# A change to a kernel

A Trainium2 kernel in raw Bass. Each change is traced through the code before it is run; then its result is given, and at the end why.

## The inputs

From the reference program:

~~~python
kernel_name = 'mk_decoder_postln_d1_seqx_r4_14c534'
~~~

The reference program's inputs, by name, type and shape:

~~~text
x: float32 [4, 512, 256]
ctx_1024: float32 [4, 512, 256]
L0_attn_Wq: float32 [256, 128]
L0_attn_Wk: float32 [256, 128]
L0_attn_Wg1: float32 [256, 16]
L0_attn_Wg2: float32 [16, 128]
L0_attn_Wv: float32 [256, 256]
L0_attn_Wg: float32 [256, 256]
L0_attn_bg: float32 [256]
L0_attn_Wo: float32 [256, 256]
L0_xattn_W_q: float32 [256, 256]
L0_xattn_W_k: float32 [256, 256]
L0_xattn_W_v: float32 [256, 256]
L0_xattn_W_o: float32 [256, 256]
L0_xattn_b_o: float32 [256]
L0_ffn_W_r: float32 [256, 256]
L0_ffn_W_k: float32 [256, 256]
L0_ffn_W_v: float32 [256, 256]
L0_ffn_mu_r: float32 [256]
L0_ffn_mu_k: float32 [256]
~~~

## The kernel

This version passes the check below. Parts that the changes do not touch are left out, as marked.

~~~python
from contextlib import ExitStack
import concourse.bass as bass
from concourse import mybir
ALU = mybir.AluOpType
ACT = mybir.ActivationFunctionType
F32 = mybir.dt.float32
BF16 = mybir.dt.bfloat16
AX = mybir.AxisListType
P = 128
B, S, D = 4, 512, 256
H = 16
DK, DV = 8, 16
HD = 16
ND = D // P
NT = S // P
NG = H // 4
EPS = 1e-5
LAG = 5
SLOTS_K = [0, 0, 1, 1, 0, 2]
SLOTS_Q = [0, 1, 0, 1, 2, 0]
NS = 16 * len(SLOTS_K)
NR = NS + 3
STEPS = range(-2, B + 2)
def stages(s):
    return [x if 0 <= x < B else None for x in (s + 2, s + 1, s, s - 1, s - 2)]
SIDE_USES = {
# ... lines 27 to 35 left out
def gate_slot(r):
    return 10 if r >= 2 else 9
def scan_slot(s):
    return 5 if s == -1 else 8
def scan_bank(s, name):
    if name[0] == "o":
        return 7 if s < 0 else 0
    return 5 + int(name[2:]) % 2 if s < 0 else 2
MAXIMA = {}
for _which, _slot, _quarters, _heads in (("b", 0, 10 * NT, range(LAG, H)), ("o", 10, 5 * NT, range(LAG))):
    _tiles = [(_h, _i) for _h in _heads for _i in range(NT)]
# ... lines 47 to 49 left out
PARTS = {(2, 3): ("b", 1), (6, 2): ("b", 2), (10, 1): ("b", 3), (14, 0): ("o", 0)}
ROWS = {(3, 2): ("b", 1), (6, 3): ("b", 2), (10, 3): ("b", 3), (14, 3): ("o", 0)}
def number_uses():
    uses, signals, at = {}, {}, {}
    def use(name, batch, bank):
        if batch is None:
            return
        uses[bank] = uses.get(bank, 0) + 1
        if name not in ("o0", "o1"):
            signals[bank] = signals.get(bank, 0) + 1
        at[name, batch] = (bank, uses[bank], signals.get(bank, 0))
    for s in STEPS:
        stage = dict(zip("robfe", stages(s)))
        r = stage["r"]
        for n in range(H):
            for i in range(NT):
                slot = n - scan_slot(s)
                if 0 <= slot < DV // 2 and i % 2 == 0:
                    name = f"vb{2 * slot + i // 2}"
                    use(name, stage["r"], scan_bank(s, name))
                if (slot, i) in ((1, 1), (5, 1)):
                    use(f"o{slot // 4}", stage["r"], scan_bank(s, "o"))
                if r is not None and n == gate_slot(r) and i % 2 == 1:
# ... lines 73 to 85 left out
USES = number_uses()
BANK = {name: use[0] for (name, _), use in USES.items()}
FIRST = 1
def count(per, b, n):
    return b * per + (n + FIRST)
def build(nc, t):
    ctx = ExitStack()
    with ctx:
        def sb(name, shape, dt=F32):
            return ctx.enter_context(nc.sbuf_tensor(name, shape, dt))
        counting = []
        def sem(name):
            counting.append(ctx.enter_context(nc.semaphore(name)))
            return counting[-1]
        banks = [ctx.enter_context(nc.psum_tensor(f"bank{i}", [P, 512], F32)) for i in range(8)]
        full = [sem(f"bank{i}_full") for i in range(8)]
        free = [sem(f"bank{i}_free") for i in range(8)]
        wq = sb("wq", [P, ND, P])
        wk = sb("wk", [P, ND, P])
        wg1 = sb("wg1", [P, ND, 16])
        wg2 = sb("wg2", [16, P])
        wv = sb("wv", [P, ND, D])
        wg = sb("wg", [P, ND, D])
# ... lines 109 to 118 left out
        mur = sb("mur", [P, ND])
        muk = sb("muk", [P, ND])
        hsel = sb("hsel", [P, 2, 32])
        vsel = sb("vsel", [3 * H, P], BF16)
        mavg = sb("mavg", [P, P])
        ident = sb("ident", [P, P])
        identb = sb("identb", [P, P], BF16)
        vsel32 = sb("vsel32", [3 * H, P])
        eps = sb("eps", [P, 1])
        one = sb("one", [P, 1])
        mhalf = sb("mhalf", [P, NT])
# ... lines 130 to 133 left out
        qT = sb("qT", [P, S])
        kT = sb("kT", [P, S])
        kg1 = sb("kg1", [16, S])
        VB = sb("VB", [3 * H, DV, S], BF16)
        kz = sb("kz", [P, 3, S])
        ab = sb("ab", [P, 3, S])
        U = sb("U", [P, 2, S])
        St = sb("St", [P, 2, S])
        Pq = sb("Pq", [P, 2, S])
# ... lines 143 to 148 left out
        full32 = sb("full32", [P, ND, S])
        parts = sb("parts", [P, 3, ND, S], BF16)
        cT = sb("cT", [P, ND, S])
        KS = sb("KS", [NR, H, S], BF16)
        QS = sb("QS", [NR, H, S], BF16)
        Vs = sb("Vs", [P, NT, H, 32])
        MX = sb("MX", [P, H * NT])
        MR = sb("MR", [P, 2, 16])
        MP = sb("MP", [P, 8, 16], BF16)
        mrow = sb("mrow", [48, P], BF16)
        PT = sb("PT", [P, 2, NT, S])
        den = sb("den", [P, S])
        OT = sb("OT", [P, NG, S])
# ... lines 162 to 172 left out
        w_in = ctx.enter_context(nc.semaphore("w_in"))
        w2_in = ctx.enter_context(nc.semaphore("w2_in"))
        cst = ctx.enter_context(nc.semaphore("cst"))
        ks_set = ctx.enter_context(nc.semaphore("ks_set"))
        xT_in = sem("xT_in"); xt_in = sem("xt_in"); cT_in = sem("cT_in")
        v_hi = sem("v_hi"); v_r1 = sem("v_r1"); v_mid = sem("v_mid"); v_lo = sem("v_lo")
        v_in = sem("v_in")
        kz_abs = sem("kz_abs"); kz_exp = sem("kz_exp"); kz_ln = sem("kz_ln")
        kz_ls = sem("kz_ls"); decay = sem("decay")
        z_abs = sem("z_abs"); z_exp = sem("z_exp"); z_ln = sem("z_ln"); z_ls = sem("z_ls"); z_sig = sem("z_sig")
        gate_z = sem("gate_z")
        s_done = sem("s_done"); p_done = sem("p_done"); r_done = sem("r_done")
# ... lines 185 to 196 left out
        x2_done = sem("x2_done"); mix_p = sem("mix_p"); mix_done = sem("mix_done")
        r_abs = sem("r_abs"); r_exp = sem("r_exp"); r_ln = sem("r_ln"); r_ls = sem("r_ls"); r_sig = sem("r_sig")
        ka2 = sem("ka2"); f_mul = sem("f_mul"); x3_done = sem("x3_done"); o_out = sem("o_out")
        loads = [(wv, "wv"), (wg1, "wg1"), (wg2, "wg2"), (vsel32, "vsel"), (wq, "wq"), (wk, "wk"), (wg, "wg"),
                 (bg, "bg"), (ident, "ident"), (mur, "mur"), (muk, "muk"), (hsel, "hsel"), (mavg, "mavg")]
        loads2 = [(xwk, "xwk"), (wo, "wo"), (xwq, "xwq"), (xwv, "xwv"), (xwo, "xwo"),
                  (fwr, "fwr"), (fwk, "fwk"), (fwv, "fwv")]
        W_ALL = 16 * len(loads)
        W2_ALL = 16 * (len(loads2) + 1)
        CST = 9
        out_v = t["out"].rearrange("b (t p) d -> b p t d", p=P)
        xtok_v = t["x"].rearrange("b (t p) d -> b p t d", p=P)
        def full_of(name, b):
            bank, _, signal = USES.get((name, b), (0, 0, 0))
            return full[bank], signal + FIRST
        def free_for(name, b):
            bank, use, _ = USES[name, b]
            return free[bank], use - 1 + FIRST
        def read(name, b):
            bank, use, _ = USES[name, b]
            return free[bank], use + FIRST
        def bank_of(name, b):
            return BANK[name] if b is None else USES[name, b][0]
        def filled(name, b=None):
            return full[bank_of(name, b)]
        def emptied(name, b=None):
            return free[bank_of(name, b)]
        def bank(name, b=None):
            return banks[bank_of(name, b)]
        def tokens(name):
            return bank(name)[:, :].rearrange("p (t n) -> p t n", t=2)
        block = ctx.enter_context(nc.Block())
        @block.sync
        def _(sp):
            sp.dma_start(xT[:, :, :], t["xT"][0]).then_inc(xT_in, 16)
# ... lines 232 to 240 left out
            def keys_in(b, g):
                sp.wait_ge(ks_set, 3)
                sp.wait_ge(K_out, count(48, b, 48))
                sp.wait_ge(*full_of(f"s{4 * g + 3}.2", b - 1))
                sp.wait_ge(*full_of(f"s{4 * g + 3}.3", b - 1))
                for s, part in enumerate(SLOTS_K):
                    heads = t["k_parts"][b, part, g // 2].rearrange("(h d) n -> d h n", d=HD)
                    sp.dma_start(KS[HD * s:HD * s + HD, 4 * g:4 * g + 4, :],
                                 heads[:, 4 * (g % 2):4 * (g % 2) + 4, :]).then_inc(K_in[g], 16)
            def queries_in(b, g):
                sp.wait_ge(Q_out, count(48, b, 48))
                sp.wait_ge(*full_of(f"s{4 * g + 3}.2", b - 1))
                sp.wait_ge(*full_of(f"s{4 * g + 3}.3", b - 1))
                for s, part in enumerate(SLOTS_Q):
                    heads = t["q_parts"][b, part, g // 2].rearrange("(h d) n -> d h n", d=HD)
                    sp.dma_start(QS[HD * s:HD * s + HD, 4 * g:4 * g + 4, :],
                                 heads[:, 4 * (g % 2):4 * (g % 2) + 4, :]).then_inc(Q_in[g], 16)
            for s in STEPS:
# ... lines 259 to 266 left out
                    sp.wait_ge(x3_done, count(NT, e, NT))
                    sp.dma_start(out_v[e], y3[:, :, :]).then_inc(o_out, 16)
                if r is not None:
                    sp.wait_ge(*full_of(f"vb{DV - 1}", r - 1))
                    sp.wait_ge(*full_of(f"vb{DV - 2}", r - 1))
                    for p, part in enumerate((v_hi, v_mid, v_lo)):
                        sp.wait_ge(part, count(1, r, 1))
                        for m in range(ND):
                            sp.dma_start(VB[H * p + 8 * m:H * p + 8 * m + 8, :, :], parts[:, p, m, :]).then_inc(v_in, 16)
                if o is not None:
                    for p, part in enumerate((K_hi, K_mid, K_lo)):
                        sp.wait_ge(part, count(1, o, 1))
                        sp.dma_start(t["k_parts"][o, p].rearrange("t p n -> p t n"), parts[:, p, :, :]).then_inc(K_out, 16)
                    keys_in(o, 0)
                    if o + 1 < B:
                        sp.wait_ge(x1_done, count(NT, o, NT))
                        sp.dma_start(xtok[:, :, :], xtok_v[o + 1]).then_inc(xt_in, 16)
                if o is not None:
                    keys_in(o, 1)
                    for p, part in enumerate((Q_hi, Q_mid, Q_lo)):
                        sp.wait_ge(part, count(1, o, 1))
                        sp.dma_start(t["q_parts"][o, p].rearrange("t p n -> p t n"), parts[:, p, :, :]).then_inc(Q_out, 16)
                    queries_in(o, 0)
                    queries_in(o, 1)
# ... lines 291 to 293 left out
                if o is not None:
                    keys_in(o, 2)
                    queries_in(o, 2)
            sp.wait_ge(o_out, 16 * B + FIRST)
            sp.wait_ge(K_out, 48 * B + FIRST)
            sp.wait_ge(Q_out, 48 * B + FIRST)
        @block.tensor
        def _(pe):
            pe.wait_ge(w_in, W_ALL)
            pe.wait_ge(cst, CST)
            def project(out, w_of, x_of):
                for k in range(ND):
                    ins = pe.matmul(out, w_of(k), x_of(k), start=(k == 0), stop=(k == ND - 1))
                return ins
            def by_feature(name, b, w, m, x):
                pe.wait_ge(*free_for(name, b))
                project(bank(name)[:, :], lambda k: w[:, k, m * P:(m + 1) * P], lambda k: x[:, k, :]).then_inc(filled(name), 1)
            def by_token(name, b, x, w, m, tiles=ND):
                pe.wait_ge(*free_for(name, b))
                for half in range(2):
                    tt = 2 * m + half
                    for k in range(tiles):
                        ins = pe.matmul(bank(name)[:, half * D:(half + 1) * D], x[:, k, tt * P:(tt + 1) * P],
                                        w[:, k, :], start=(k == 0), stop=(k == tiles - 1))
                ins.then_inc(filled(name), 1)
            def turn(name, b, x, m):
                pe.wait_ge(*free_for(name, b))
                for tt in range(NT):
                    ins = pe.transpose(bank(name)[:, tt * P:(tt + 1) * P], x[:, tt, m * P:(m + 1) * P], ident[:, :])
                ins.then_inc(filled(name), 1)
            def broadcast_value(a, e):
                if e == 0:
                    pe.wait_ge(v_in, count(96, a, 96))
                pe.wait_ge(*free_for(f"vb{e}", a))
                pe.matmul(bank(f"vb{e}", a)[:, :], vsel[:, :], VB[:, e, :], start=True, stop=True).then_inc(filled(f"vb{e}", a), 1)
            def reduce_step(a, e):
                g, j, i = e // 8, (e % 8) // 2, e % 2
                pe.wait_ge(p_done, count(DV, a, e + 1))
                if e % 8 == 0:
                    pe.wait_ge(*free_for(f"o{g}", a))
                pe.matmul(bank(f"o{g}", a)[32 * j:32 * j + 32, :], hsel[:, i, :], Pq[:, e % 2, :],
                          start=(i == 0), stop=(i == 1)).then_inc(r_done, 1)
            def max_rows(b, g):
                pe.wait_ge(m_parts, count(NG, b, g + 1))
                pe.wait_ge(*free_for(f"mr{g}", b))
                pe.transpose(bank(f"mr{g}")[:, 0:P // 2].bitcast(BF16),
                             MP[:, :, :].rearrange("p s n -> p (s n)"), identb[:, :]).then_inc(filled(f"mr{g}"), 1)
            def max_tile(b, h, i):
                if h % 4 == 0 and i == 0:
                    pe.wait_ge(K_in[h // 4], count(96, b, 96))
                    pe.wait_ge(Q_in[h // 4], count(96, b, 96))
                n = f"m{h}.{i}"
                pe.wait_ge(*free_for(n, b))
                pe.matmul(bank(n)[:, :], QS[0:NS, h, i * P:(i + 1) * P], KS[0:NS, h, :],
                          start=True, stop=True).then_inc(filled(n), 1)
            def score_tile(b, h, i):
                if i == 0 and h % 4 == 0:
                    pe.wait_ge(m_in, count(16 * NG, b, 16 * (h // 4 + 1)))
                n = f"s{h}.{i}"
                pe.wait_ge(*free_for(n, b))
                pe.matmul(bank(n)[:, :], KS[0:NR, h, i * P:(i + 1) * P], QS[0:NR, h, :],
                          start=True, stop=True).then_inc(filled(n), 1)
            def value_tile(b, h, i):
                g, j = h // 4, h % 4
                pe.wait_ge(*read(f"s{h}.{i}", b))
                if h == 0 and i == 0:
                    pe.wait_ge(*read("V0", b))
                    pe.wait_ge(*read("V1", b))
                if j == 0 and i == 0:
                    pe.wait_ge(*free_for(f"pv{g}", b))
                ins = pe.matmul(bank(f"pv{g}")[32 * j:32 * j + 32, :], Vs[:, i, h, :], PT[:, h % 2, i, :],
                                start=(i == 0), stop=(i == NT - 1))
                if i == NT - 1:
                    ins.then_inc(pv_done, 1)
            def projecting(r, at, slot):
                if at == (1, 0):
                    pe.wait_ge(xT_in, count(16, r, 16))
                    by_feature("gv0", r, wv, 0, xT)
                if at == (1, 1):
                    by_feature("gv1", r, wv, 1, xT)
                if at == (1, 3):
                    pe.wait_ge(*free_for("gg1", r))
                    project(bank("gg1")[0:16, :], lambda k: wg1[:, k, :], lambda k: xT[:, k, :]).then_inc(filled("gg1"), 1)
                if at == (2, 3):
                    pe.wait_ge(*read("gg1", r))
                    pe.wait_ge(*free_for("gg", r))
                    pe.matmul(bank("gg")[:, :], wg2[:, :], kg1[:, :], start=True, stop=True).then_inc(filled("gg"), 1)
                if at == (3, 0):
                    by_feature("gq", r, wq, 0, xT)
                if at == (3, 1):
                    by_feature("gk", r, wk, 0, xT)
                if at in ((gate_slot(r), 1), (gate_slot(r), 3)):
                    m = at[1] // 2
                    by_feature(f"gz{m}", r, wg, m, xT)
                i = at[1]
                if 0 <= slot < DV // 2 and i % 2 == 0:
                    broadcast_value(r, 2 * slot + i // 2)
                if 1 <= slot <= DV // 2 and i % 2 == 1:
                    reduce_step(r, 2 * (slot - 1) + i // 2)
            def gated_end(o, at, slot):
                if slot == DV // 2 and at in ((0, 0), (0, 1)):
                    reduce_step(o, DV - 2 + at[1])
                if at == (1, 2):
                    pe.wait_ge(*read("o0", o))
                    pe.wait_ge(*read("o1", o))
                    pe.wait_ge(*free_for("mean", o))
                    project(bank("mean")[:, :], lambda k: mavg[:, :], lambda k: oS[:, k, :]).then_inc(filled("mean"), 1)
                if at == (2, 2):
                    pe.wait_ge(o_sq, count(1, o, 1))
                    pe.wait_ge(*free_for("var", o))
                    project(bank("var")[:, :], lambda k: mavg[:, :], lambda k: sq[:, k, :]).then_inc(filled("var"), 1)
                if at == (3, 2):
                    pe.wait_ge(w2_in, W2_ALL)
                    pe.wait_ge(cT_in, count(16, o, 16))
                    by_feature("K0", o, xwk, 0, cT)
                if at == (3, 3):
                    by_feature("K1", o, xwk, 1, cT)
                if at == (4, 2):
                    pe.wait_ge(gated, count(1, o, 1))
                    by_token("gy0", o, oS, wo, 0)
                if at == (4, 3):
                    by_token("gy1", o, oS, wo, 1)
                if at == (6, 0):
                    pe.wait_ge(x1_done, count(NT, o, NT))
                    turn("gt0", o, x1, 0)
                if at == (6, 1):
                    turn("gt1", o, x1, 1)
                if at == (7, 0):
                    pe.wait_ge(*read("gt0", o))
                    pe.wait_ge(*read("gt1", o))
                    by_feature("Q0", o, xwq, 0, x1T)
                if at == (7, 1):
                    by_feature("Q1", o, xwq, 1, x1T)
# ... lines 427 to 477 left out
        def _(act):
            act.preload_act_table_set("natural_log_exp_and_others")
            act.wait_ge(w_in, W_ALL)
            act.wait_ge(cst, CST)
            def projecting(r, at, slot):
                if at in ((1, 2), (1, 3)):
                    m = at[1] - 2
                    act.wait_ge(*full_of(f"gv{m}", r))
                    if m == 0:
                        act.wait_ge(Q_lo, count(1, r - 2, 1) if r >= 2 else FIRST)
                    act.activation(full32[:, m, :], bank(f"gv{m}")[:, :], ACT.Copy).then_inc(emptied(f"gv{m}"), 1)
                if at == (1, 3):
                    act.wait_ge(*read("gv0", r))
                    act.wait_ge(*read("gv1", r))
                    act.wait_ge(Q_out, count(48, r - 2, 48) if r >= 2 else FIRST)
                    act.activation(parts[:, 0, :, :], full32[:, :, :], ACT.Copy).then_inc(v_hi, 1)
                if at == (2, 0):
                    act.wait_ge(*full_of("gg1", r))
                    act.activation(kg1[:, :], bank("gg1")[0:16, :], ACT.Copy).then_inc(emptied("gg1"), 1)
                if at == (2, 3):
                    act.wait_ge(v_r1, count(1, r, 1))
                    act.activation(parts[:, 1, :, :], full32[:, :, :], ACT.Copy).then_inc(v_mid, 1)
                if at == (3, 1):
                    act.wait_ge(*full_of("gg", r))
                    act.activation(kz[:, 0, :], bank("gg")[:, :], ACT.Copy).then_inc(emptied("gg"), 1)
                if at == (3, 2):
                    act.wait_ge(*full_of("gq", r))
                    act.wait_ge(p_done, count(DV, r, 0))
                    act.activation(qT[:, :], bank("gq")[:, :], ACT.Copy).then_inc(emptied("gq"), 1)
                if at == (3, 3):
                    act.wait_ge(*full_of("gk", r))
                    act.wait_ge(s_done, count(DV, r, 0))
                    act.activation(kT[:, :], bank("gk")[:, :], ACT.Copy, scale=float(DK) ** -0.5).then_inc(emptied("gk"), 1)
                if at == (3, 3):
# ... lines 512 to 537 left out
                if at == (12, 3):
                    act.wait_ge(z_exp, count(1, r, 1))
                    act.activation(ab[:, 1:3, :], ab[:, 1:3, :], ACT.Ln, bias=one[:, :]).then_inc(z_ln, 1)
                if (slot, at[1]) == (5, 0):
                    act.wait_ge(r_done, count(DV, r, 8))
                    act.wait_ge(*full_of("gy1", r - 1))
                    act.activation(oS[:, 0, :], bank("o0", r)[:, :], ACT.Copy).then_inc(emptied("o0", r), 1)
            def gated_end(o, at):
                if at == (0, 3):
                    act.wait_ge(z_ls, count(1, o, 1))
                    act.activation(ab[:, 1:3, :], ab[:, 1:3, :], ACT.Exp).then_inc(z_sig, 1)
                if at == (0, 2):
                    act.wait_ge(r_done, count(DV, o, DV))
                    act.activation(oS[:, 1, :], bank("o1", o)[:, :], ACT.Copy).then_inc(emptied("o1", o), 1)
                if at == (2, 1):
                    act.wait_ge(*read("mean", o))
                    act.activation(sq[:, :, :], oS[:, :, :], ACT.Square).then_inc(o_sq, 1)
                if at == (3, 0):
                    act.wait_ge(*full_of("var", o))
                    act.wait_ge(gate_z, count(1, o, 1))
                    act.activation(rsd, bank("var")[:, :], ACT.Ln, bias=eps[:, :]).then_inc(emptied("var"), 1)
                    act.wait_ge(*read("var", o))
                    act.activation(rsd, rsd, ACT.Exp, scale=-0.5).then_inc(o_rs, 1)
                if at == (4, 0):
                    for m in range(ND):
                        act.wait_ge(*full_of(f"K{m}", o))
                        act.wait_ge(v_lo, count(1, min(o + 1, B - 1), 1))
                        act.activation(full32[:, m, :], bank(f"K{m}")[:, :], ACT.Copy).then_inc(emptied(f"K{m}"), 1)
                    act.wait_ge(*read("K0", o))
                    act.wait_ge(*read("K1", o))
                    act.wait_ge(v_in, count(96, min(o + 1, B - 1), 96))
                    act.wait_ge(Q_out, count(48, o, 0))
                    act.activation(parts[:, 0, :, :], full32[:, :, :], ACT.Copy).then_inc(K_hi, 1)
                if at == (5, 0):
                    act.wait_ge(K_r1, count(1, o, 1))
                    act.activation(parts[:, 1, :, :], full32[:, :, :], ACT.Copy).then_inc(K_mid, 1)
                if at == (6, 2):
                    for m in range(ND):
                        act.wait_ge(*full_of(f"gt{m}", o))
                        act.wait_ge(*full_of("Q1", o - 1))
                        act.activation(x1T[:, m, :], bank(f"gt{m}")[:, :], ACT.Copy).then_inc(emptied(f"gt{m}"), 1)
                if at == (7, 2):
                    for m in range(ND):
                        act.wait_ge(*full_of(f"Q{m}", o))
                        act.wait_ge(K_lo, count(1, o, 1))
                        act.activation(full32[:, m, :], bank(f"Q{m}")[:, :], ACT.Copy,
                                       scale=float(HD) ** -0.5).then_inc(emptied(f"Q{m}"), 1)
                    act.wait_ge(*read("Q0", o))
                    act.wait_ge(*read("Q1", o))
                    act.wait_ge(K_out, count(48, o, 48))
                    act.activation(parts[:, 0, :, :], full32[:, :, :], ACT.Copy).then_inc(Q_hi, 1)
                if at == (8, 1):
                    act.wait_ge(Q_r1, count(1, o, 1))
                    act.activation(parts[:, 1, :, :], full32[:, :, :], ACT.Copy).then_inc(Q_mid, 1)
# ... lines 592 to 622 left out
            def max_rows(b, g):
                act.wait_ge(*full_of(f"mr{g}", b))
                act.wait_ge(m_in, count(16 * NG, b, 16 * g))
                act.activation(mrow[:, :], bank(f"mr{g}")[0:48, 0:P // 2].bitcast(BF16), ACT.Copy).then_inc(emptied(f"mr{g}"), 1)
                act.wait_ge(*read(f"mr{g}", b))
                act.dma_start(QS[NS:NR, 4 * g:4 * g + 4, :], mrow[:, :]).then_inc(m_in, 16)
            def exp_tile(b, h, i):
                n = f"s{h}.{i}"
                act.wait_ge(*full_of(n, b))
                if i == 0:
                    act.wait_ge(pv_done, FIRST + max(H * b + h - 1, 0))
                act.activation(PT[:, h % 2, i, :], bank(n)[:, :], ACT.Exp).then_inc(emptied(n), 1)
            def unload(b, g):
                act.wait_ge(pv_done, count(H, b, 4 * (g + 1)))
                act.wait_ge(*full_of("y1", b - 1))
                act.activation(OT[:, g, :], bank(f"pv{g}")[:, :], ACT.Copy).then_inc(emptied(f"pv{g}"), 1)
            def invert(b, g):
                act.wait_ge(d_sh, count(NG, b, g + 1))
                act.activation(den[:, :], den[:, :], ACT.Ln).then_inc(d_ln, 1)
                act.wait_ge(d_ln, count(NG, b, g + 1))
                act.activation(den[:, :], den[:, :], ACT.Exp, scale=-1.0).then_inc(d_inv, 1)
            for s in STEPS:
                r, o, b, f, e = stages(s)
                stage = {"r": r, "o": o, "b": b, "f": f, "e": e}
                for n in range(H):
                    group = ((f, NG - 1) if n == 1 else (b, n // 4 - 1)) if n % 4 == 1 else (None, None)
                    for i in range(NT):
# ... lines 650 to 663 left out
                        if n == 0 and i == 3 and b is not None:
                            for m in range(2):
                                act.wait_ge(*full_of(f"V{m}", b))
                                act.wait_ge(pv_done, count(H, b, 0))
                                act.activation(Vs[:, 2 * m:2 * m + 2, :, 0:HD],
                                               bank(f"V{m}")[:, :].rearrange("p (t h e) -> p t h e", t=2, e=HD),
                                               ACT.Copy).then_inc(emptied(f"V{m}"), 1)
        @block.vector
        def _(dve):
            dve.memset(eps[:, :], EPS).then_inc(cst, 1)
            dve.memset(eps4[:, :], EPS).then_inc(cst, 1)
            dve.memset(zero[:, :], 0.0).then_inc(cst, 1)
            dve.memset(MP[:, :, :], 0.0).then_inc(cst, 1)
            dve.memset(one[:, :], 1.0).then_inc(cst, 1)
            dve.memset(x2T[:, :, 0:1], 0.0).then_inc(cst, 1)
            dve.wait_ge(w_in, W_ALL)
            dve.tensor_copy(vsel[:, :], vsel32[:, :]).then_inc(cst, 1)
            dve.tensor_copy(identb[:, :], ident[:, :]).then_inc(cst, 1)
            dve.memset(Vs[:, :, :, HD:HD + 1], 1.0).then_inc(ks_set, 1)
            dve.memset(Vs[:, :, :, HD + 1:32], 0.0).then_inc(ks_set, 1)
            dve.memset(KS[NS:NR, :, :], -1.0).then_inc(ks_set, 1)
            dve.wait_ge(cst, CST)
            def first_rest(hi, r1, b):
                dve.wait_ge(hi, count(1, b, 1))
                dve.tensor_tensor(full32[:, :, :], full32[:, :, :], parts[:, 0, :, :], ALU.subtract).then_inc(r1, 1)
            def second_rest(mid, lo, b):
                dve.wait_ge(mid, count(1, b, 1))
                dve.tensor_tensor(parts[:, 2, :, :], full32[:, :, :], parts[:, 1, :, :], ALU.subtract).then_inc(lo, 1)
            def statistics(n, src, b):
                for tt in range(NT):
                    ins = dve.bn_stats(st[n][:, tt, :], src[:, tt, :])
                ins.then_inc(st_done[n], 1)
                dve.wait_ge(st_done[n], count(1, b, 1))
                for tt in range(NT):
                    ins = dve.bn_aggr(mv[n][:, tt, :], st[n][:, tt, :])
                ins.then_inc(mv_done[n], 1)
            def norm(n, src, dst, done, b):
                dve.wait_ge(rs_done[n], count(1, b, 1))
                for tt in range(NT):
                    dve.tensor_scalar(dst[:, tt, :], src[:, tt, :], mv[n][:, tt, 0:1], rs[n][:, tt:tt + 1],
                                      ALU.subtract, ALU.mult).then_inc(done, 1)
            def projecting(r, at, slot):
                if at == (1, 3):
                    first_rest(v_hi, v_r1, r)
                if at == (2, 2):
                    second_rest(v_mid, v_lo, r)
                if at == (4, 2):
                    dve.wait_ge(kz_ln, count(1, r, 1))
                    dve.scalar_tensor_tensor(ab[:, 0, :], kz[:, 0, :], 0.0, ab[:, 0, :], ALU.min, ALU.subtract)\
                       .then_inc(kz_ls, 1)
                i = at[1]
                if 0 <= slot < DV // 2:
                    e = 2 * slot + i // 2
                    if i % 2 == 0:
                        dve.wait_ge(*full_of(f"vb{e}", r))
                        if e == 0:
                            dve.wait_ge(*read("gk", r))
                        dve.tensor_tensor(U[:, e % 2, :], kT[:, :], bank(f"vb{e}", r)[:, :], ALU.mult).then_inc(emptied(f"vb{e}", r), 1)
                    else:
                        dve.wait_ge(*read(f"vb{e}", r))
                        if e == 1 or e == 0:
                            dve.wait_ge(decay, count(1, r, 1))
                        dve.wait_ge(p_done, count(DV, r, max(e - 1, 0)))
                        dve.tensor_tensor_scan(St[:, e % 2, :], ab[:, 0, :], U[:, e % 2, :], 0.0, ALU.mult, ALU.add)\
                           .then_inc(s_done, 1)
            def gated_end(o, at):
                if at == (4, 1):
                    first_rest(K_hi, K_r1, o)
                if at == (7, 3):
                    first_rest(Q_hi, Q_r1, o)
                if at == (8, 2):
                    second_rest(Q_mid, Q_lo, o)
                if at == (0, 1):
                    dve.wait_ge(z_ln, count(1, o, 1))
                    dve.scalar_tensor_tensor(ab[:, 1:3, :], kz[:, 1:3, :], 0.0, ab[:, 1:3, :], ALU.min, ALU.subtract)\
                       .then_inc(z_ls, 1)
                if at == (2, 0):
                    dve.wait_ge(*full_of("mean", o))
                    for g in range(ND):
                        ins = dve.tensor_tensor(oS[:, g, :], oS[:, g, :], bank("mean")[:, :], ALU.subtract)
                    ins.then_inc(emptied("mean"), 1)
                if at == (5, 0):
                    for m in range(2):
                        dve.wait_ge(*full_of(f"gy{m}", o))
                        if m == 0:
                            dve.wait_ge(xt_in, count(16, o, 16))
                        dve.tensor_tensor(xtok[:, 2 * m:2 * m + 2, :], tokens(f"gy{m}"),
                                          xtok[:, 2 * m:2 * m + 2, :], ALU.add).then_inc(emptied(f"gy{m}"), 1)
                    dve.wait_ge(*read("gy0", o))
                    dve.wait_ge(*read("gy1", o))
                    statistics(0, xtok, o)
                if at == (5, 2):
                    dve.wait_ge(x1b_done, count(1, o, 0))
                    dve.wait_ge(*full_of("gt1", o - 1))
                    norm(0, xtok, x1, x1_done, o)
# ... lines 759 to 798 left out
            def last_norm(e, at):
                if at == (0, 2):
                    dve.wait_ge(*read("w1", e))
                    dve.tensor_tensor(ra[:, :, :], ra[:, :, :], x2[:, :, :], ALU.add).then_inc(f_mul, 1)
                if at == (0, 3):
                    dve.wait_ge(f_mul, count(1, e, 1))
                    statistics(2, ra, e)
                if at == (1, 2):
                    norm(2, ra, y3, x3_done, e)
            def max_tile(b, h, i):
                n = f"m{h}.{i}"
                dve.wait_ge(*full_of(n, b))
                if h % 4 == 0 and i == 0:
                    dve.wait_ge(m_parts, count(NG, b - 1, h // 4 + 1) if b else FIRST)
                dve.tensor_reduce(MX[:, NT * h + i:NT * h + i + 1], bank(n)[:, :], AX.X, ALU.max).then_inc(emptied(n), 1)
            def spread(b, g):
                dve.wait_ge(*read(f"pv{g}", b))
                dve.wait_ge(normal, count(NG, b, g))
                dve.stream_shuffle(den[:, :], OT[:, g, :], [HD] * 32).then_inc(d_sh, 1)
            def normalise(b, g):
                dve.wait_ge(d_inv, count(NG, b, g + 1))
                dve.tensor_tensor(OT[:, g, :], OT[:, g, :], den[:, :], ALU.mult).then_inc(normal, 1)
# ... lines 821 to 842 left out
        def _(pool):
# ... lines 844 to 846 left out
            def second_rest(mid, lo, b):
                pool.wait_ge(mid, count(1, b, 1))
                pool.tensor_tensor(parts[:, 2, :, :], full32[:, :, :], parts[:, 1, :, :], ALU.subtract).then_inc(lo, 1)
            def inverse_deviation(n, b):
                pool.wait_ge(mv_done[n], count(1, b, 1))
                pool.tensor_tensor(rs[n][:, :], mv[n][:, :, 1], eps4[:, :], ALU.add).then_inc(ve_done[n], 1)
                pool.wait_ge(ve_done[n], count(1, b, 1))
                pool.tensor_tensor(rs[n][:, :], rs[n][:, :], mhalf[:, :], ALU.pow).then_inc(rs_done[n], 1)
            def projecting(r, at, slot):
                i = at[1]
                if 0 <= slot < DV // 2 and i % 2 == 1:
                    e = 2 * slot + i // 2
                    pool.wait_ge(s_done, count(DV, r, e + 1))
                    if e == 0:
                        pool.wait_ge(*read("gq", r))
                    pool.wait_ge(r_done, count(DV, r, max(e - 1, 0)))
                    pool.tensor_tensor(Pq[:, e % 2, :], qT[:, :], St[:, e % 2, :], ALU.mult).then_inc(p_done, 1)
            def gated_end(o, at):
                if at == (1, 0):
                    pool.wait_ge(z_sig, count(1, o, 1))
                    pool.tensor_tensor(kz[:, 1:3, :], kz[:, 1:3, :], ab[:, 1:3, :], ALU.mult).then_inc(gate_z, 1)
                if at == (2, 1):
                    pool.wait_ge(o_sq, count(1, o, 1))
                    pool.wait_ge(gate_z, count(1, o, 1))
                    pool.tensor_tensor(oS[:, :, :], oS[:, :, :], kz[:, 1:3, :], ALU.mult).then_inc(o_gate, 1)
                if at == (3, 1):
                    pool.wait_ge(o_rs, count(1, o, 1))
                    pool.wait_ge(o_gate, count(1, o, 1))
                    pool.tensor_tensor(oS[:, :, :], oS[:, :, :], rsd.unsqueeze(1).broadcast_to([P, ND, S]),
                                       ALU.mult).then_inc(gated, 1)
                if at == (5, 0):
                    second_rest(K_mid, K_lo, o)
                if at == (5, 1):
                    inverse_deviation(0, o)
                if at == (6, 3):
                    pool.wait_ge(w2_in, W2_ALL)
                    pool.wait_ge(x1_done, count(NT, o, NT))
                    pool.wait_ge(x2_done, count(NT, o - 1, 0) if o else FIRST)
                    pool.tensor_tensor(x1b[:, o % 2, :, :], x1[:, :, :], xbo[:, :].unsqueeze(1).broadcast_to([P, NT, D]),
                                       ALU.add).then_inc(x1b_done, 1)
            def feed_forward(f, at):
                if at == (2, 3):
                    inverse_deviation(1, f)
            def max_parts(b, g):
                pool.wait_ge(*read(f"m{4 * g + 3}.{NT - 2}", b))
                pool.wait_ge(*read(f"m{4 * g + 3}.{NT - 1}", b))
                pool.wait_ge(*full_of(f"mr{(g - 1) % NG}", b if g else b - 1))
                m = MX[:, 16 * g:16 * g + 16]
                ops = [lambda: pool.tensor_tensor(MP[:, 0, :], m, zero[:, :], ALU.add),
                       lambda: pool.tensor_tensor(MR[:, 0, :], m, MP[:, 0, :], ALU.subtract),
                       lambda: pool.tensor_tensor(MP[:, 1, :], MR[:, 0, :], zero[:, :], ALU.add)]
                for k, op in enumerate(ops):
                    op().then_inc(m_step, 1)
                    pool.wait_ge(m_step, count(3 * NG, b, 3 * g + k + 1))
                pool.tensor_tensor(MP[:, 2, :], MR[:, 0, :], MP[:, 1, :], ALU.subtract).then_inc(m_parts, 1)
# ... lines 902 to 916 left out
def layouts(i):
    import numpy as np
    def rows(w):
        return np.ascontiguousarray(w.reshape(-1, P, w.shape[1]).transpose(1, 0, 2))
    def by_feature(x):
        return np.ascontiguousarray(x.transpose(0, 2, 1).reshape(B, ND, P, S).transpose(0, 2, 1, 3))
    eh = np.arange(D).reshape(H, DV).T.reshape(-1)
    xwo = np.zeros((NG, 4, 32, D), np.float32)
    xwo[:, :, :HD] = i["L0_xattn_W_o"].reshape(NG, 4, HD, D)
    hsel = np.zeros((P, 2, 32), np.float32)
    vsel = np.zeros((3 * H, P), np.float32)
    for r in range(P):
        for s in range(2):
            hsel[r, s, 16 * s + r // DK] = 1
        for s in range(3):
            vsel[H * s + r // DK, r] = 1
    r = np.arange(P)
    mavg = ((r[:, None] % H) == (r[None, :] % H)).astype(np.float32) / DV
    return {
# ... lines 936 to 942 left out
        "fwr": rows(i["L0_ffn_W_r"].T), "fwk": rows(i["L0_ffn_W_k"].T), "fwv": rows(i["L0_ffn_W_v"].T),
        "mur": np.ascontiguousarray(i["L0_ffn_mu_r"].reshape(ND, P).T),
        "muk": np.ascontiguousarray(i["L0_ffn_mu_k"].reshape(ND, P).T),
        "hsel": hsel, "vsel": vsel, "mavg": mavg,
        "ident": np.eye(P, dtype=np.float32),
    }
def kernel(**inputs):
    import numpy as np
    import concourse.bacc as bacc
    from concourse.bass_utils import run_bass_kernel_spmd
    nc = bacc.Bacc("TRN2", target_bir_lowering=False, num_devices=1)
    arrays, t = {}, {}
    for name, a in layouts({k: np.asarray(v) for k, v in inputs.items()}).items():
        arrays[f"in_{name}"] = np.ascontiguousarray(a)
        t[name] = nc.dram_tensor(f"in_{name}", a.shape, mybir.dt.from_np(a.dtype), kind="ExternalInput").ap()
    for name in ("k_parts", "q_parts"):
        t[name] = nc.dram_tensor(name, (B, 3, ND, P, S), BF16, kind="Internal").ap()
    t["out"] = nc.dram_tensor("out_0", (B, S, D), F32, kind="ExternalOutput").ap()
    build(nc, t)
    r = run_bass_kernel_spmd(nc, [arrays], core_ids=[0])
    return r.results[0]["out_0"]
~~~

## The check

Each version is built for the chip and then run in the instruction-level simulator with its race detector on. The run must end, and the outputs must be finite and agree with the reference within bounds. A version can fail by a data race, a semaphore race, a deadlock, NaN or inf, wrong values, a read of memory that it has not written, or a refusal by the build. The simulator fills memory that was never written with NaN and refuses most reads of bytes that still belong to an earlier tile. The race detector takes semaphore waits and drains, with what follows from them, as order. Queue order serves between TensorE's matmuls and transposes, except in the row-tile case below; on another engine it does not order a compute instruction's write after an earlier compute instruction's read, whatever the distance. It also counts as data races, when nothing orders them, two engines on one PSUM bank and 32-partition quadrant, reads included; two matmuls from different row tiles of one tiling mode into one bank and quadrant; and two Pool instructions in which different Q7 cores both read or both write the same 16 partitions, the cores being counted from each operand's start partition. A wait on an engine's compute instruction covers its earlier compute instructions. Most reads of SBUF or PSUM bytes last written under another tensor's name are refused, padding included.

## Change 1, to the kernel above

~~~diff
--- before.py
+++ after.py
@@ -18,6 +18,9 @@
 LAG = 5
 SLOTS_K = [0, 0, 1, 1, 0, 2]
 SLOTS_Q = [0, 1, 0, 1, 2, 0]
+VQ = 4
+VE = DV // VQ
+VR = 2 * VE
 NS = 16 * len(SLOTS_K)
 NR = NS + 3
 STEPS = range(-2, B + 2)
@@ -38,9 +41,7 @@
 def scan_slot(s):
     return 5 if s == -1 else 8
 def scan_bank(s, name):
-    if name[0] == "o":
-        return 7 if s < 0 else 0
-    return 5 + int(name[2:]) % 2 if s < 0 else 2
+    return 7 if s < 0 else 0
 MAXIMA = {}
 for _which, _slot, _quarters, _heads in (("b", 0, 10 * NT, range(LAG, H)), ("o", 10, 5 * NT, range(LAG))):
     _tiles = [(_h, _i) for _h in _heads for _i in range(NT)]
@@ -64,9 +65,6 @@
         for n in range(H):
             for i in range(NT):
                 slot = n - scan_slot(s)
-                if 0 <= slot < DV // 2 and i % 2 == 0:
-                    name = f"vb{2 * slot + i // 2}"
-                    use(name, stage["r"], scan_bank(s, name))
                 if (slot, i) in ((1, 1), (5, 1)):
                     use(f"o{slot // 4}", stage["r"], scan_bank(s, "o"))
                 if r is not None and n == gate_slot(r) and i % 2 == 1:
@@ -119,11 +117,9 @@
         mur = sb("mur", [P, ND])
         muk = sb("muk", [P, ND])
         hsel = sb("hsel", [P, 2, 32])
-        vsel = sb("vsel", [3 * H, P], BF16)
         mavg = sb("mavg", [P, P])
         ident = sb("ident", [P, P])
         identb = sb("identb", [P, P], BF16)
-        vsel32 = sb("vsel32", [3 * H, P])
         eps = sb("eps", [P, 1])
         one = sb("one", [P, 1])
         mhalf = sb("mhalf", [P, NT])
@@ -134,7 +130,7 @@
         qT = sb("qT", [P, S])
         kT = sb("kT", [P, S])
         kg1 = sb("kg1", [16, S])
-        VB = sb("VB", [3 * H, DV, S], BF16)
+        VB = sb("VB", [P, VR, S])
         kz = sb("kz", [P, 3, S])
         ab = sb("ab", [P, 3, S])
         U = sb("U", [P, 2, S])
@@ -175,8 +171,8 @@
         cst = ctx.enter_context(nc.semaphore("cst"))
         ks_set = ctx.enter_context(nc.semaphore("ks_set"))
         xT_in = sem("xT_in"); xt_in = sem("xt_in"); cT_in = sem("cT_in")
-        v_hi = sem("v_hi"); v_r1 = sem("v_r1"); v_mid = sem("v_mid"); v_lo = sem("v_lo")
-        v_in = sem("v_in")
+        v_32 = sem("v_32"); v_out = sem("v_out"); u_done = sem("u_done")
+        v_in = [sem(f"v_in{q}") for q in range(VQ)]
         kz_abs = sem("kz_abs"); kz_exp = sem("kz_exp"); kz_ln = sem("kz_ln")
         kz_ls = sem("kz_ls"); decay = sem("decay")
         z_abs = sem("z_abs"); z_exp = sem("z_exp"); z_ln = sem("z_ln"); z_ls = sem("z_ls"); z_sig = sem("z_sig")
@@ -197,13 +193,13 @@
         x2_done = sem("x2_done"); mix_p = sem("mix_p"); mix_done = sem("mix_done")
         r_abs = sem("r_abs"); r_exp = sem("r_exp"); r_ln = sem("r_ln"); r_ls = sem("r_ls"); r_sig = sem("r_sig")
         ka2 = sem("ka2"); f_mul = sem("f_mul"); x3_done = sem("x3_done"); o_out = sem("o_out")
-        loads = [(wv, "wv"), (wg1, "wg1"), (wg2, "wg2"), (vsel32, "vsel"), (wq, "wq"), (wk, "wk"), (wg, "wg"),
+        loads = [(wv, "wv"), (wg1, "wg1"), (wg2, "wg2"), (wq, "wq"), (wk, "wk"), (wg, "wg"),
                  (bg, "bg"), (ident, "ident"), (mur, "mur"), (muk, "muk"), (hsel, "hsel"), (mavg, "mavg")]
         loads2 = [(xwk, "xwk"), (wo, "wo"), (xwq, "xwq"), (xwv, "xwv"), (xwo, "xwo"),
                   (fwr, "fwr"), (fwk, "fwk"), (fwv, "fwv")]
         W_ALL = 16 * len(loads)
         W2_ALL = 16 * (len(loads2) + 1)
-        CST = 9
+        CST = 8
         out_v = t["out"].rearrange("b (t p) d -> b p t d", p=P)
         xtok_v = t["x"].rearrange("b (t p) d -> b p t d", p=P)
         def full_of(name, b):
@@ -225,6 +221,10 @@
             return banks[bank_of(name, b)]
         def tokens(name):
             return bank(name)[:, :].rearrange("p (t n) -> p t n", t=2)
+        def values_in(queue, r, q):
+            heads = t["v_rows"][r].rearrange("t (h q e) n -> q (t h) (e n)", q=VQ, e=VE)
+            at = VE * (q % 2)
+            queue.dma_start(VB[:, at:at + VE, :], heads[q].unsqueeze(1).broadcast_to([H, DK, VE * S])).then_inc(v_in[q], 16)
         block = ctx.enter_context(nc.Block())
         @block.sync
         def _(sp):
@@ -267,12 +267,12 @@
                     sp.wait_ge(x3_done, count(NT, e, NT))
                     sp.dma_start(out_v[e], y3[:, :, :]).then_inc(o_out, 16)
                 if r is not None:
-                    sp.wait_ge(*full_of(f"vb{DV - 1}", r - 1))
-                    sp.wait_ge(*full_of(f"vb{DV - 2}", r - 1))
-                    for p, part in enumerate((v_hi, v_mid, v_lo)):
-                        sp.wait_ge(part, count(1, r, 1))
-                        for m in range(ND):
-                            sp.dma_start(VB[H * p + 8 * m:H * p + 8 * m + 8, :, :], parts[:, p, m, :]).then_inc(v_in, 16)
+                    sp.wait_ge(v_32, count(ND, r, ND))
+                    sp.dma_start(t["v_rows"][r].rearrange("t p n -> p t n"), full32[:, :, :]).then_inc(v_out, 16)
+                    sp.wait_ge(v_out, count(16, r, 16))
+                    sp.wait_ge(u_done, count(DV, r, 0))
+                    for q in range(2):
+                        values_in(sp, r, q)
                 if o is not None:
                     for p, part in enumerate((K_hi, K_mid, K_lo)):
                         sp.wait_ge(part, count(1, o, 1))
@@ -295,6 +295,7 @@
                     keys_in(o, 2)
                     queries_in(o, 2)
             sp.wait_ge(o_out, 16 * B + FIRST)
+            sp.wait_ge(v_out, 16 * B + FIRST)
             sp.wait_ge(K_out, 48 * B + FIRST)
             sp.wait_ge(Q_out, 48 * B + FIRST)
         @block.tensor
@@ -321,11 +322,6 @@
                 for tt in range(NT):
                     ins = pe.transpose(bank(name)[:, tt * P:(tt + 1) * P], x[:, tt, m * P:(m + 1) * P], ident[:, :])
                 ins.then_inc(filled(name), 1)
-            def broadcast_value(a, e):
-                if e == 0:
-                    pe.wait_ge(v_in, count(96, a, 96))
-                pe.wait_ge(*free_for(f"vb{e}", a))
-                pe.matmul(bank(f"vb{e}", a)[:, :], vsel[:, :], VB[:, e, :], start=True, stop=True).then_inc(filled(f"vb{e}", a), 1)
             def reduce_step(a, e):
                 g, j, i = e // 8, (e % 8) // 2, e % 2
                 pe.wait_ge(p_done, count(DV, a, e + 1))
@@ -386,8 +382,6 @@
                     m = at[1] // 2
                     by_feature(f"gz{m}", r, wg, m, xT)
                 i = at[1]
-                if 0 <= slot < DV // 2 and i % 2 == 0:
-                    broadcast_value(r, 2 * slot + i // 2)
                 if 1 <= slot <= DV // 2 and i % 2 == 1:
                     reduce_step(r, 2 * (slot - 1) + i // 2)
             def gated_end(o, at, slot):
@@ -486,17 +480,11 @@
                     if m == 0:
                         act.wait_ge(Q_lo, count(1, r - 2, 1) if r >= 2 else FIRST)
                     act.activation(full32[:, m, :], bank(f"gv{m}")[:, :], ACT.Copy).then_inc(emptied(f"gv{m}"), 1)
-                if at == (1, 3):
-                    act.wait_ge(*read("gv0", r))
-                    act.wait_ge(*read("gv1", r))
-                    act.wait_ge(Q_out, count(48, r - 2, 48) if r >= 2 else FIRST)
-                    act.activation(parts[:, 0, :, :], full32[:, :, :], ACT.Copy).then_inc(v_hi, 1)
+                    act.wait_ge(*read(f"gv{m}", r))
+                    act.sem_inc(v_32, 1)
                 if at == (2, 0):
                     act.wait_ge(*full_of("gg1", r))
                     act.activation(kg1[:, :], bank("gg1")[0:16, :], ACT.Copy).then_inc(emptied("gg1"), 1)
-                if at == (2, 3):
-                    act.wait_ge(v_r1, count(1, r, 1))
-                    act.activation(parts[:, 1, :, :], full32[:, :, :], ACT.Copy).then_inc(v_mid, 1)
                 if at == (3, 1):
                     act.wait_ge(*full_of("gg", r))
                     act.activation(kz[:, 0, :], bank("gg")[:, :], ACT.Copy).then_inc(emptied("gg"), 1)
@@ -538,6 +526,10 @@
                 if at == (12, 3):
                     act.wait_ge(z_exp, count(1, r, 1))
                     act.activation(ab[:, 1:3, :], ab[:, 1:3, :], ACT.Ln, bias=one[:, :]).then_inc(z_ln, 1)
+                if (slot, at[1]) in ((2, 1), (4, 1)):
+                    act.wait_ge(u_done, count(DV, r, VE * (slot // 2)))
+                    act.wait_ge(v_out, count(16, r, 16))
+                    values_in(act, r, slot // 2 + 1)
                 if (slot, at[1]) == (5, 0):
                     act.wait_ge(r_done, count(DV, r, 8))
                     act.wait_ge(*full_of("gy1", r - 1))
@@ -561,11 +553,10 @@
                 if at == (4, 0):
                     for m in range(ND):
                         act.wait_ge(*full_of(f"K{m}", o))
-                        act.wait_ge(v_lo, count(1, min(o + 1, B - 1), 1))
+                        act.wait_ge(v_out, count(16, min(o + 1, B - 1), 16))
                         act.activation(full32[:, m, :], bank(f"K{m}")[:, :], ACT.Copy).then_inc(emptied(f"K{m}"), 1)
                     act.wait_ge(*read("K0", o))
                     act.wait_ge(*read("K1", o))
-                    act.wait_ge(v_in, count(96, min(o + 1, B - 1), 96))
                     act.wait_ge(Q_out, count(48, o, 0))
                     act.activation(parts[:, 0, :, :], full32[:, :, :], ACT.Copy).then_inc(K_hi, 1)
                 if at == (5, 0):
@@ -677,7 +668,6 @@
             dve.memset(one[:, :], 1.0).then_inc(cst, 1)
             dve.memset(x2T[:, :, 0:1], 0.0).then_inc(cst, 1)
             dve.wait_ge(w_in, W_ALL)
-            dve.tensor_copy(vsel[:, :], vsel32[:, :]).then_inc(cst, 1)
             dve.tensor_copy(identb[:, :], ident[:, :]).then_inc(cst, 1)
             dve.memset(Vs[:, :, :, HD:HD + 1], 1.0).then_inc(ks_set, 1)
             dve.memset(Vs[:, :, :, HD + 1:32], 0.0).then_inc(ks_set, 1)
@@ -703,10 +693,6 @@
                     dve.tensor_scalar(dst[:, tt, :], src[:, tt, :], mv[n][:, tt, 0:1], rs[n][:, tt:tt + 1],
                                       ALU.subtract, ALU.mult).then_inc(done, 1)
             def projecting(r, at, slot):
-                if at == (1, 3):
-                    first_rest(v_hi, v_r1, r)
-                if at == (2, 2):
-                    second_rest(v_mid, v_lo, r)
                 if at == (4, 2):
                     dve.wait_ge(kz_ln, count(1, r, 1))
                     dve.scalar_tensor_tensor(ab[:, 0, :], kz[:, 0, :], 0.0, ab[:, 0, :], ALU.min, ALU.subtract)\
@@ -714,13 +700,13 @@
                 i = at[1]
                 if 0 <= slot < DV // 2:
                     e = 2 * slot + i // 2
-                    if i % 2 == 0:
-                        dve.wait_ge(*full_of(f"vb{e}", r))
+                    if i % 2 == 0 and r == 0:
+                        dve.wait_ge(v_in[e // VE], count(16, r, 16))
                         if e == 0:
                             dve.wait_ge(*read("gk", r))
-                        dve.tensor_tensor(U[:, e % 2, :], kT[:, :], bank(f"vb{e}", r)[:, :], ALU.mult).then_inc(emptied(f"vb{e}", r), 1)
-                    else:
-                        dve.wait_ge(*read(f"vb{e}", r))
+                        dve.tensor_tensor(U[:, e % 2, :], kT[:, :], VB[:, e % VR, :], ALU.mult).then_inc(u_done, 1)
+                    if i % 2 == 1:
+                        dve.wait_ge(u_done, count(DV, r, e + 1))
                         if e == 1 or e == 0:
                             dve.wait_ge(decay, count(1, r, 1))
                         dve.wait_ge(p_done, count(DV, r, max(e - 1, 0)))
@@ -854,13 +840,24 @@
                 pool.tensor_tensor(rs[n][:, :], rs[n][:, :], mhalf[:, :], ALU.pow).then_inc(rs_done[n], 1)
             def projecting(r, at, slot):
                 i = at[1]
-                if 0 <= slot < DV // 2 and i % 2 == 1:
+                if r > 0 and 0 <= slot < DV // 2 and i % 2 == 0:
                     e = 2 * slot + i // 2
-                    pool.wait_ge(s_done, count(DV, r, e + 1))
+                    pool.wait_ge(v_in[e // VE], count(16, r, 16))
                     if e == 0:
-                        pool.wait_ge(*read("gq", r))
-                    pool.wait_ge(r_done, count(DV, r, max(e - 1, 0)))
-                    pool.tensor_tensor(Pq[:, e % 2, :], qT[:, :], St[:, e % 2, :], ALU.mult).then_inc(p_done, 1)
+                        pool.wait_ge(*read("gk", r))
+                        pool.wait_ge(*full_of("var", r - 1))
+                    if e >= 2:
+                        pool.wait_ge(s_done, count(DV, r, e - 1))
+                    pool.tensor_tensor(U[:, e % 2, :], kT[:, :], VB[:, e % VR, :], ALU.mult).then_inc(u_done, 1)
+                done = 2 * slot + i // 2 - 1
+                if i % 2 == 1 and 0 <= done < DV:
+                    multiply(r, done)
+            def multiply(r, e):
+                pool.wait_ge(s_done, count(DV, r, e + 1))
+                if e == 0:
+                    pool.wait_ge(*read("gq", r))
+                pool.wait_ge(r_done, count(DV, r, max(e - 1, 0)))
+                pool.tensor_tensor(Pq[:, e % 2, :], qT[:, :], St[:, e % 2, :], ALU.mult).then_inc(p_done, 1)
             def gated_end(o, at):
                 if at == (1, 0):
                     pool.wait_ge(z_sig, count(1, o, 1))
@@ -924,12 +921,9 @@
     xwo = np.zeros((NG, 4, 32, D), np.float32)
     xwo[:, :, :HD] = i["L0_xattn_W_o"].reshape(NG, 4, HD, D)
     hsel = np.zeros((P, 2, 32), np.float32)
-    vsel = np.zeros((3 * H, P), np.float32)
     for r in range(P):
         for s in range(2):
             hsel[r, s, 16 * s + r // DK] = 1
-        for s in range(3):
-            vsel[H * s + r // DK, r] = 1
     r = np.arange(P)
     mavg = ((r[:, None] % H) == (r[None, :] % H)).astype(np.float32) / DV
     return {
@@ -943,7 +937,7 @@
         "fwr": rows(i["L0_ffn_W_r"].T), "fwk": rows(i["L0_ffn_W_k"].T), "fwv": rows(i["L0_ffn_W_v"].T),
         "mur": np.ascontiguousarray(i["L0_ffn_mu_r"].reshape(ND, P).T),
         "muk": np.ascontiguousarray(i["L0_ffn_mu_k"].reshape(ND, P).T),
-        "hsel": hsel, "vsel": vsel, "mavg": mavg,
+        "hsel": hsel, "mavg": mavg,
         "ident": np.eye(P, dtype=np.float32),
     }
 def kernel(**inputs):
@@ -957,6 +951,7 @@
         t[name] = nc.dram_tensor(f"in_{name}", a.shape, mybir.dt.from_np(a.dtype), kind="ExternalInput").ap()
     for name in ("k_parts", "q_parts"):
         t[name] = nc.dram_tensor(name, (B, 3, ND, P, S), BF16, kind="Internal").ap()
+    t["v_rows"] = nc.dram_tensor("v_rows", (B, ND, P, S), F32, kind="Internal").ap()
     t["out"] = nc.dram_tensor("out_0", (B, S, D), F32, kind="ExternalOutput").ap()
     build(nc, t)
     r = run_bass_kernel_spmd(nc, [arrays], core_ids=[0])
~~~

### Trace

1. Hunks in order.
   - Constants VQ=4, VE=4, VR=8. `scan_bank` now serves only the `o` banks, and the `vb` uses leave `number_uses`.
   - `vsel` and `vsel32` go. `VB` becomes `[P, VR, S]` F32.
   - The semaphores v_hi/v_r1/v_mid/v_lo/v_in become v_32, v_out, u_done and v_in[0..3].
   - One load goes, and CST falls from 9 to 8. `values_in` is added.
   - SP stores full32 to `v_rows` and loads chunks 0 and 1. A final wait on v_out is added.
   - PE loses `broadcast_value`.
   - ACT loses the V splits, gains `sem_inc(v_32)`, and issues chunks 2 and 3. The K copy waits on v_out.
   - DVE computes U only for r == 0.
   - Pool computes U for r > 0 and calls `multiply(r, done)` one half-slot later.
   - `layouts` drops vsel, and the `v_rows` DRAM tensor is added.

2. CST. The printed DVE increments before the change are six memsets plus two copies, which is 8, and one more must be unseen (mhalf on Pool or similar), giving 9. Removing the vsel copy leaves 8, which matches `CST = 8`. W_ALL follows `len(loads)`.

3. Is full32 stored before it is filled? ACT copies gv{m}, waits `read(f"gv{m}", r)`, then runs `sem_inc(v_32, 1)`. The wait covers the copy's completion, so the increment follows the data. SP waits `count(ND, r, ND)`, which is 3 for r=0 with FIRST=1. Two increments on a base of 1 give 3.

4. Is full32 overwritten during the store? The K copy waits `v_out` for min(o+1, 3), and r = o+1 within a step, so that is the right batch. The gv write for r=1 has only `FIRST` on Q_lo. However, ACT in step -2 issued chunks 2 and 3 after `v_out, count(16, 0, 16)`, at n=10 and n=12, so the order holds.

5. Addressing of `values_in`. `v_rows[r]` is (2, 128, 512), and 128 splits into h=8, q=4, e=4. Stride of h is 16 rows and 8·16 = 128, so (t h) merges to 16 heads. Broadcast by DK=8 gives 128 partitions × 2048 elements, matching `VB[:, at:at+4, :]`. Partition p receives head p//8, which agrees with the deleted `vsel[H * s + r // DK, r]`. Both ends are DRAM or SBUF, a legal plain copy with a repeated source.

6. Reuse of VB. Chunk 2 overwrites slots 0..3 and waits `u_done` at 4·1 (value 5 for r=0), so U for e=0..3 is done. Chunk 3 waits for 8 of them. Chunks 0 and 1 of the next batch wait for all DV of the previous one. Each `v_in[q]` gets 16 per batch. The removed waits on `vb` full and free are replaced by these.

7. Reuse of U. For r=0 on DVE, U e=2 rewrites U[0], which scan 0 read. Before it, `dve.wait_ge(u_done, count(DV, r, e + 1))` for e=1 waits on an instruction later than scan 0 on the same engine, and so covers it. For r>0, Pool waits `s_done, count(DV, r, e - 1)` for e >= 2. For e = 0 it waits on `var` of r-1, which lies beyond the whole previous scan.

8. Pool arithmetic is legal: kT, VB and U are all SBUF, and no PSUM operand is involved. The Trainium skill's GPSIMD page bars PSUM, and this elementwise multiplication is merely slower there.

9. Does the delayed `multiply` still run for every e? The old code ran e = 2·slot + i//2 for slot 0..7 and i odd, which is 0..15. The new line is `done = 2 * slot + i // 2 - 1`. At slot 0, i=1 gives -1 (skipped) and i=3 gives 0. At slot 4 the values are 7 and 8. At slot 7 they are 13 and 14. Value 15 requires slot 8, i=1.

10. Is slot 8 reached? `scan_slot(s)` returns 5 for s == -1 and 8 otherwise, and n runs over H=16. In step -1, n=13 gives slot 8 and `multiply(1, 15)` runs. In step -2 (r=0), n=15 gives slot 7, so e=15 is not issued there. On the PE side this tail is carried by `gated_end(o, at, slot)` with `slot == DV // 2`, calling `reduce_step(o, 14)` and `reduce_step(o, 15)`.

11. Does Pool carry the tail elsewhere? Pool's `gated_end(o, at)` is printed: (1,0), (2,1), (3,1), (5,0), (5,1), (6,3), with no multiply. Its hidden loop lines are untouched by the diff and `multiply` is a new name, so that loop cannot call it. In step -1, n=0, the slot for r=1 is -5, giving a negative `done`. The remaining doubt is whether the unseen loop passes an unusual slot; before the change nothing on Pool needed slot 8.

12. Consequence for r=0. p_done starts at 1 and receives 15 increments, reaching 16. PE `reduce_step(0, 15)` waits `count(16, 0, 16)` = 17, at n=0 of step -1. Could batch 1 supply the missing increment? ACT's qT copy at (3,2) waits `count(DV, 1, 0)` = 17. DVE's scan e=0 of r=1 waits the same 17. Pool's `multiply(1, 0)` waits `s_done` at 16+1+1 = 18, and that comes only from the blocked scan. Pool cannot even begin U for r=1: it waits on `full_of("var", 0)`, which follows PE's stuck reduction. The cycle is closed: PE waits for p_done, p_done for the scan, the scan for p_done.

13. Other places, briefly. With `vb` gone, `r_done` still serves Pq reuse through `r_done, count(DV, r, max(e - 1, 0))`. The final SP wait `16 * B + FIRST` on v_out matches four stores. VB's 16 KiB per partition matches its former free size of 16·512·2 bytes, so space is unchanged there.

14. Weighing. The DMA and buffer orders followed above close with named waits. The missing `multiply(0, 15)` is met on every schedule at the start of step -1, and no other increment can raise p_done to 17. The forecast is a hang, with PE, ACT and DVE all waiting on p_done.

Verdict before the run: it deadlocks (chance of passing: 5 in 100).

### Result

The version deadlocked.

~~~text
DeadlockException: Deadlock detected!
simulate(): machine quiescent with 16 timeline(s) still parked — deadlock:
  Core 0: PE waits for PL, PL waits for ACT, ACT waits for PE.
  Core 0: PE is stuck at I-640 (Matmult, kernel.py:330): p_done (Sem142) is 16 and must be >= 17. PL I-5540 (TensorTensor, kernel.py:860) would add 1, but comes 12 instructions after I-5518, where PL is stuck; 45 more instructions would add to it.
  Core 0: PL is stuck at I-5518 (TensorTensor, kernel.py:864): z_sig (Sem139) is 1 and must be >= 2. ACT I-2997 (Activation, kernel.py:540) would add 1, but co
~~~

## Trying a fix

Steps 10 to 12 found this: p_done stays at 16, below the 17 that I-640 needs, because `multiply(0, 15)` is never issued. PL's I-5518 on z_sig is downstream. Batches 2 and 3 lack it too: 46 later increments remain, not 48. Pool's `gated_end` is to supply the tail here, except for batch 1.

~~~diff
--- before.py
+++ after.py
@@ -860,4 +860,6 @@
                 pool.tensor_tensor(Pq[:, e % 2, :], qT[:, :], St[:, e % 2, :], ALU.mult).then_inc(p_done, 1)
             def gated_end(o, at):
+                if at == (0, 0) and scan_slot(o - 2) + DV // 2 == H:
+                    multiply(o, DV - 1)
                 if at == (1, 0):
                     pool.wait_ge(z_sig, count(1, o, 1))
~~~

Batch o was projected in step o - 2, so the condition holds for batches 0, 2 and 3 and excludes batch 1, whose slot 8 falls at n=13. Each batch then gives 16 p_done increments. The new call waits only for scan 15 and reductions up to 13, all reached in the previous step, so no new cycle appears. The risks are the left-out Pool loop not calling `gated_end` at (0, 0), and a race that the hang hid. Chance of passing: 83 in 100.

The patched version passed the check.

The run confirms that batches 0, 2 and 3 lacked their last product and that a call at (0, 0) supplies it, so the left-out Pool loop does reach `gated_end` there. The patch cures the fault, adds no wait beyond those inside `multiply`, and gives up no part of the change. The run says nothing of the change's other hunks one by one, and the patched version was not run on a chip.

## Why change 1 failed

The rule is arithmetic on the code's own counts: a wait for at least a count passes only if the starting value, plus the increments of instructions that can complete without that wait having passed, reaches the count. The earlier kernel used `e = 2 * slot + i // 2` with no delay, so the product for e=15 fell at slot 7, which every batch reaches in its own step. The Trainium skill's page on debugging hangs lists unsatisfiable semaphore waits as a hang cause, so a chip would be expected to hang too (not run).

The trace in hindsight. Steps 9 to 12 decided it by counting the products. Step 14's "PE, ACT and DVE all waiting on p_done" is false: of the engines in the message only PE waits there. ACT's stop is likely its r_done wait at (0, 2), and DVE's likely `full_of("mean", o)` at (2, 0). Step 12's cycle, "p_done for the scan, the scan for p_done", is not the reported one: Pool stops sooner, at z_sig, and the loop is PE, Pool, ACT. Step 11's doubt about the slot passed is settled by the runs. Step 2's ninth cst increment was a guess.

To carry over. When a loop's work is delayed by one slot, count the calls in every phase for each batch, and check that the last index still falls inside the shortest phase or has its own tail call that can run without its consumer's wait having passed.
